# Deeper prefetch ring for the up-projection reload, and overlapped work around the final product scale

A Trainium2 kernel in raw Bass, reviewed for correctness before it was run.

## The reference

~~~python
import numpy as np
import jax
import jax.numpy as jnp
def _softmax(x, axis=-1):
    return jax.nn.softmax(x, axis=axis)
def _gelu(x):
    return jax.nn.gelu(x, approximate=True)
def _silu(x):
    return jax.nn.silu(x)
def _sigmoid(x):
    return jax.nn.sigmoid(x)
def _layernorm(x, axis=-1, eps=1e-05):
    m = jnp.mean(x, axis=axis, keepdims=True)
    v = jnp.var(x, axis=axis, keepdims=True)
    return (x - m) / jnp.sqrt(v + eps)
def _scatter_add(tgt, idx, src, axis=0):
    return tgt.at[idx].add(src)
def _segment_sum(src, seg, n):
    return jax.ops.segment_sum(src, seg, n)
kernel_name = 'mk_adaln_ffn_d1_seqx_r2_412dc3'
def setup_inputs(seed: int=0):
    np.random.seed(seed)
    _w = jnp.asarray
    def _rec_inputs():
        import jax
        import jax.numpy as jnp
        _rk = jax.random.key(seed)
        x = -0.0003929 + 0.9999 * jax.random.normal(jax.random.fold_in(_rk, 1), (32, 128, 512), jnp.float32)
        _lenS = 128 - jax.random.randint(jax.random.fold_in(_rk, 7), (32,), 0, max(1, 128 // 4) + 1, jnp.int32)
        _lenS2 = 128 - jax.random.randint(jax.random.fold_in(_rk, 8), (32,), 0, max(1, 128 // 4) + 1, jnp.int32)
        itok_B_0_63 = jax.random.randint(jax.random.fold_in(_rk, 11), (32,), 0, 64, jnp.int32)
        return (x, itok_B_0_63)
    x, itok_B_0_63 = _rec_inputs()
    def _L0_cond_setup():
        import jax, jax.numpy as jnp
        import numpy as np
        NUM_CATEGORIES = 64
        INPUT_DIM = 512
        HIDDEN_DIM = 512
        B = 128
        S = 64
        key = jax.random.key(seed)
        kx, kc, kw = jax.random.split(key, 3)
        x = jax.random.normal(kx, (B, S, INPUT_DIM), dtype=jnp.float32)
        cat_ids = jax.random.randint(kc, (B,), 0, NUM_CATEGORIES, dtype=jnp.int32)
        W = 0.02 * jax.random.normal(kw, (NUM_CATEGORIES, INPUT_DIM, HIDDEN_DIM), dtype=jnp.float32)
        b = jnp.zeros((NUM_CATEGORIES, HIDDEN_DIM), dtype=jnp.float32)
        return {'x': x, 'cat_ids': cat_ids, 'W': W, 'b': b}
    _L0_cond_all = _L0_cond_setup()
    _L0_cond_in = {k: v for k, v in _L0_cond_all.items() if k in ('W', 'b')}
    del _L0_cond_all
    def _L0_ffn_setup():
        import jax, jax.numpy as jnp
        import numpy as np
        BLOCK = 32
        W_BITS = 4
        ACT_BITS = 16
        def act_qdq(x):
            qmax = 2.0 ** (ACT_BITS - 1) - 1.0
            scale = jnp.maximum(jnp.max(jnp.abs(x)) / qmax, 1e-12)
            return jnp.clip(jnp.round(x / scale), -qmax - 1.0, qmax) * scale
        def fixed_qdq_u16(x):
            scale = 1.0 / 65536.0
            return jnp.clip(jnp.round(x / scale), 0.0, 65535.0) * scale
        def lpbq_dequant(w):
            O, I = w.shape
            qmax = 2.0 ** (W_BITS - 1) - 1.0
            wb = w.reshape(O, I // BLOCK, BLOCK)
            s = jnp.maximum(jnp.max(jnp.abs(wb), axis=-1, keepdims=True) / qmax, 1e-12)
            wq = jnp.clip(jnp.round(wb / s), -qmax - 1.0, qmax) * s
            return wq.reshape(O, I)
        key = jax.random.key(seed)
        k1, k2, k3, k4 = jax.random.split(key, 4)
        B, S, H, I = (2, 2048, 512, 1536)
        x = jax.random.normal(k1, (B, S, H), jnp.float32)
        w_gate = jax.random.normal(k2, (I, H), jnp.float32) * 0.02
        w_up = jax.random.normal(k3, (I, H), jnp.float32) * 0.02
        w_down = jax.random.normal(k4, (H, I), jnp.float32) * 0.02
        return {'x': x, 'w_gate': w_gate, 'w_up': w_up, 'w_down': w_down}
    _L0_ffn_all = _L0_ffn_setup()
    _L0_ffn_in = {k: v for k, v in _L0_ffn_all.items() if k in ('w_gate', 'w_up', 'w_down')}
    del _L0_ffn_all
    return {'x': x, 'itok_B_0_63': itok_B_0_63, 'L0_cond_W': _L0_cond_in['W'], 'L0_cond_b': _L0_cond_in['b'], 'L0_ffn_w_gate': _L0_ffn_in['w_gate'], 'L0_ffn_w_up': _L0_ffn_in['w_up'], 'L0_ffn_w_down': _L0_ffn_in['w_down']}
def reference(x, itok_B_0_63, L0_cond_W, L0_cond_b, L0_ffn_w_gate, L0_ffn_w_up, L0_ffn_w_down):
    import jax
    import jax.numpy as jnp
    def _L0_cond_ref(x, cat_ids, W, b):
        import jax, jax.numpy as jnp
        import numpy as np
        NUM_CATEGORIES = 64
        INPUT_DIM = 512
        HIDDEN_DIM = 512
        B = 128
        S = 64
        selected_W = W[cat_ids]
        selected_b = b[cat_ids]
        out = jnp.einsum('bsd,bdh->bsh', x, selected_W) + selected_b[:, None, :]
        return out
    def _L0_ffn_ref(x, w_gate, w_up, w_down):
        import jax, jax.numpy as jnp
        import numpy as np
        BLOCK = 32
        W_BITS = 4
        ACT_BITS = 16
        def act_qdq(x):
            qmax = 2.0 ** (ACT_BITS - 1) - 1.0
            scale = jnp.maximum(jnp.max(jnp.abs(x)) / qmax, 1e-12)
            return jnp.clip(jnp.round(x / scale), -qmax - 1.0, qmax) * scale
        def fixed_qdq_u16(x):
            scale = 1.0 / 65536.0
            return jnp.clip(jnp.round(x / scale), 0.0, 65535.0) * scale
        def lpbq_dequant(w):
            O, I = w.shape
            qmax = 2.0 ** (W_BITS - 1) - 1.0
            wb = w.reshape(O, I // BLOCK, BLOCK)
            s = jnp.maximum(jnp.max(jnp.abs(wb), axis=-1, keepdims=True) / qmax, 1e-12)
            wq = jnp.clip(jnp.round(wb / s), -qmax - 1.0, qmax) * s
            return wq.reshape(O, I)
        x = act_qdq(x)
        up = act_qdq(x @ lpbq_dequant(w_up).T)
        gate = act_qdq(x @ lpbq_dequant(w_gate).T)
        sig = fixed_qdq_u16(jax.nn.sigmoid(gate))
        gate = act_qdq(gate * sig)
        o = act_qdq(gate * up)
        return o @ lpbq_dequant(w_down).T
    x = x + _L0_ffn_ref(_L0_cond_ref(x, itok_B_0_63, L0_cond_W, L0_cond_b), L0_ffn_w_gate, L0_ffn_w_up, L0_ffn_w_down)
    return x
_drawn_inputs = setup_inputs
def setup_inputs(seed=0):
    import zlib
    import numpy as np
    out = dict(_drawn_inputs(seed))
    spreads = {'L0_cond_b': (0.0, 0.8)}
    factors = {'L0_cond_W': 3.134, 'L0_ffn_w_gate': 3.112, 'L0_ffn_w_up': 3.134, 'L0_ffn_w_down': 3.098}
    for name, (base, spread) in spreads.items():
        noise = np.random.default_rng([zlib.crc32(name.encode()), seed]).standard_normal(out[name].shape)
        drawn = base * np.exp(spread * noise) if base else spread * noise
        out[name] = jnp.asarray(drawn.astype(out[name].dtype))
    for name, factor in factors.items():
        out[name] = (out[name] * factor).astype(out[name].dtype)
    return out
~~~

## The kernel before

This version passed the check below.

Parts that the change does not touch are left out, as marked.

~~~python
from contextlib import ExitStack
import concourse.bass as bass
from concourse import mybir
B, S, H = 32, 128, 512
CATS = 64
INNER = 1536
BLOCK = 32
P = 128
CHUNK = 512
CHUNKS = B * S // CHUNK
BPC = CHUNK // S
KH = H // P
NT = INNER // P
ROW = NT * CHUNK
PIECE_TILES = 3
PIECE = PIECE_TILES * CHUNK
Q = NT // PIECE_TILES
PIECES = Q * CHUNKS
WCOLS = INNER * H // P
WBLOCKS = WCOLS // BLOCK
TILE_BLOCKS = 512 // BLOCK
SLICES = 3
WSLICES = WCOLS // 512
BANKS = 6
PASS1 = (6, 5, 6, 5, 6, 6, 0, 0)
LEAD = 8
RING = 4
SPILLED = 19
KEPT = PIECES - SPILLED
AHEAD = 6
PASS2 = {5: (0, 0, 3, 4), 6: (4, 4, 4, 4), 7: (4, 4, 1, 0)}
MSLOTS = 4
ACT_MAG = 3
TURNED = 7
ACT_QMAX = 32767.0
W_QMAX = 7.0
TINY = 1e-12
ROUND = 1.5 * 2.0 ** 23
ROUND32 = ROUND * 32
RMAX = bass.bass_isa.ReduceOp.max
def adaln_ffn(nc, x, cats, cond_w, cond_b, w_gate, w_up, w_down, out):
    f32, f16, i16 = mybir.dt.float32, mybir.dt.float16, mybir.dt.int16
    i32, u16, bf16 = mybir.dt.int32, mybir.dt.uint16, mybir.dt.bfloat16
    ALU, ACT, AX = mybir.AluOpType, mybir.ActivationFunctionType, mybir.AxisListType
    gate_dram = nc.dram_tensor("gate_scratch", (PIECES, P, PIECE), f32, kind="Internal").ap()
    up_dram = nc.dram_tensor("up_scratch", (PIECES, P, PIECE), f32, kind="Internal").ap()
    prod_dram = nc.dram_tensor("product_scratch", (SPILLED, P, PIECE), f32, kind="Internal").ap()
    ctx = ExitStack()
    with ctx:
        arena = ctx.enter_context(nc.sbuf_tensor("arena", [P, 207 * 1024], mybir.dt.uint8))
# ... lines 51 to 53 left out
        K = 1024
# ... lines 55 to 74 left out
        R = 144 * K
        wf = place("wf", R, [WSLICES, 512], f32)
        wparts = place("wparts", R + 24 * K, [WSLICES, 2, 512], f16)
        stage = place("stage", R + 36 * K, [2, PIECE_TILES, CHUNK], f32)
        gate_ring = place("gate_ring", R, [RING, PIECE], f32)
        sig = place("sig", R + 24 * K, [2, PIECE], f32)
        back_ring = place("back_ring", R, [AHEAD, PIECE], f32)
        cond_last = place("cond_last", R + 48 * K, [1, KH, CHUNK], f32)
        xq_last = place("xq_last", R + 48 * K, [1, KH, 2, CHUNK], f16)
        up_ring = place("up_ring", R, [AHEAD, PIECE], f32)
        umag = place("umag", 96 * K, [MSLOTS, PIECE], i16)
        junk = place("junk", 108 * K, [2, PIECE], bf16)
        o_even = place("o_even", 96 * K, [Q, 2, PIECE_TILES, CHUNK], f16)
        o_odd_head = place("o_odd_head", R + 44 * K, [Q // 2, 2, PIECE_TILES, CHUNK], f16)
        o_odd_tail = place("o_odd_tail", 0, [Q // 2, 2, PIECE_TILES, CHUNK], f16)
        gate_odd = place("gate_odd", R, [PIECE], f32)
        ocode = place("ocode", R + 6 * K, [2, PIECE], i16)
        sgn = place("sgn", R + 12 * K, [2, PIECE], i16)
        gate_even = place("gate_even", R + 30 * K, [PIECE], f32)
        x_res = place("x_res", R + 36 * K, [2, H], f32)
        y_out = place("y_out", R + 40 * K, [2, H], f32)
        C = R + 56 * K
# ... lines 97 to 108 left out
        NS = 48
# ... lines 110 to 112 left out
        def cond_chunk_at(i):
            last = isinstance(i, int) and i == CHUNKS - 1
            return cond_last[:, 0:1, :, :] if last else cond_head[:, bass.ds(i, 1), :, :]
        def xq_at(i, part):
            last = isinstance(i, int) and i == CHUNKS - 1
            return xq_last[:, 0:1, :, part, :] if last else xq_head[:, bass.ds(i, 1), :, part, :]
        def act_piece(n):
            return act_codes[:, bass.ds(n, 1), :].rearrange("p a n -> p (a n)")
        def gate_piece(j):
            return (j + LEAD) % PIECES
        def product_at(j):
            if j >= PIECES - RING:
                return gate_ring[:, j % RING, :]
            return prod_ring[:, j % RING, :] if j < SPILLED + RING else prod_kept[:, j - SPILLED - RING, :]
        def back_slot(k):
            return (k + RING) % AHEAD
        def up_slot(p):
            return (p + AHEAD - 1) % AHEAD
        def max_piece(k):
            return (k - 2) % PIECES if k < 2 else k if k < PIECES - 2 else k - PIECES + 2
        def up_again(q):
            return up_ring[:, up_slot(PIECES - 4 + q % 2), :]
        def gate_again(q):
            return (gate_odd if q % 2 else gate_even)[:, :]
        def o_slot(h, q):
            if h == 0:
                return o_even[:, q, :, :, :]
            return o_odd_head[:, q, :, :, :] if q < Q // 2 else o_odd_tail[:, q - Q // 2, :, :, :]
        def stored(n, side):
            return 16 * (PIECES // 2 * side + Q // 2 * (n // Q) + n % Q // 2 + 1)
        def mag_by_act(j):
            return j % ACT_MAG == 0
        def mags_to(j):
            return sum(mag_by_act(i) == mag_by_act(j) for i in range(j + 1))
        def due(count, at, of):
            return -(-(at + 1) * count // of) + -at * count // of
        names = iter(range(NS))
# ... lines 150 to 152 left out
        psum = [ctx.enter_context(nc.psum_tensor(f"bank{n}", [P, CHUNK], f32)) for n in range(6)]
        wt_bank = ctx.enter_context(nc.psum_tensor("wt_bank", [P, 2, KH, P], f16))
        bias_bank = ctx.enter_context(nc.psum_tensor("bias_bank", [P, 512], f32))
        def down_bank(h, r):
            if h == 0:
                return psum[r][:, :]
# ... lines 159 to 163 left out
        TURN_BANKS = (wt_bank, bias_bank, psum[5], psum[4], psum[3], psum[2])
# ... lines 165 to 169 left out
        def sem(name):
            return ctx.enter_context(nc.semaphore(name))
# ... lines 172 to 190 left out
        part_maxed = sem("part_maxed")
        stage_out = [sem(f"stage_out{n}") for n in range(2)]
        gate_in = [sem(f"gate_in{n}") for n in range(RING)]
        code_made, sig_made, sigq_made = sem("code_made"), sem("sig_made"), sem("sigq_made")
        neg_made, mag_vector, mag_scalar = sem("neg_made"), sem("mag_vector"), sem("mag_scalar")
        product_made = sem("product_made")
        product_out = [sem(f"product_out{n}") for n in range(RING)]
        back_in = [sem(f"back_in{n}") for n in range(AHEAD)]
        act_made = sem("act_made")
        up_in = [sem(f"up_in{n}") for n in range(AHEAD)]
        umag_made, max_used = sem("umag_made"), sem("max_used")
        up_again_in = [sem(f"up_again_in{n}") for n in range(2)]
        gate_again_in = [sem(f"gate_again_in{n}") for n in range(2)]
        sgn_made, signed_made = sem("sgn_made"), sem("signed_made")
        ucode_made, prod_used = sem("ucode_made"), sem("prod_used")
        ocode_made, ohigh_made, o_ready = sem("ocode_made"), sem("ohigh_made"), sem("o_ready")
        xres_in = [sem(f"xres_in{n}") for n in range(2)]
        y_out_done = [sem(f"y_out_done{n}") for n in range(2)]
        ky_made = sem("ky_made")
        out_done, y_made, piece_used = sem("out_done"), sem("y_made"), sem("piece_used")
        third_coded, third_high, third_ready = sem("third_coded"), sem("third_high"), sem("third_ready")
        part_max, all_max = sem("part_max"), sem("all_max")
        scalar_step, scale_ready = sem("scalar_step"), sem("scale_ready")
        pm = [scalar_column() for _ in range(8)]
        am = [scalar_column() for _ in range(8)]
        (WG, COND, WU, WD, GATE, ACTV, UP, PROD) = range(8)
        w_mul = [scalar_column() for _ in range(3)]
        w_div = [scalar_column() for _ in range(3)]
        s_x, k_x = scalar_column(), scalar_column()
        s_g, k_g, s_u, k_u = (scalar_column() for _ in range(4))
# ... lines 221 to 223 left out
        R_X, R_GATE, R_ACT, R_UP, R_PROD = 1, 2, 3, 4, 5
# ... lines 225 to 228 left out
        wf_down = wf[:, :, :].rearrange("p (m j) c -> p m (j c)", m=KH)
        def piece_rows(dram, n):
            return dram[bass.ds(n, 1), :, :].rearrange("a p n -> (a p) n")
        def held(eng, value):
# ... lines 233 to 237 left out
        def _(sp):
# ... lines 239 to 283 left out
            def load_gate(j):
                n = gate_piece(j)
                sp.wait_ge(stage_out[n % Q % 2], stored(n, 0))
                sp.dma_start(gate_ring[:, j % RING, :], piece_rows(gate_dram, n)).then_inc(gate_in[j % RING], 16)
            def store_product(j):
                sp.wait_ge(product_made, j + 1)
                sp.dma_start(piece_rows(prod_dram, j), prod_ring[:, j % RING, :]).then_inc(product_out[j % RING], 16)
            sp.wait_ge(w_low, 3 * WSLICES)
            for j in range(RING):
# ... lines 293 to 296 left out
                if 1 <= j <= SPILLED:
                    store_product(j - 1)
            for k in range(SPILLED):
                sp.wait_ge(product_out[k % RING], 16 * (k // RING) + 16)
                if k < AHEAD - RING:
                    sp.wait_ge(sigq_made, PIECES - AHEAD + RING + k + 1)
                else:
                    sp.wait_ge(act_made, KEPT + k - AHEAD + 1)
                sp.dma_start(back_ring[:, back_slot(k), :], piece_rows(prod_dram, k)).then_inc(back_in[back_slot(k)], 16)
            for p in range(PIECES - 2):
                n = max_piece(p + 2)
                if p < AHEAD:
                    sp.wait_ge(act_made, PIECES - AHEAD + p + 1)
                else:
                    sp.wait_ge(umag_made, 2 + p - AHEAD + 1)
                sp.wait_ge(stage_out[n % Q % 2], stored(n, 1))
                sp.dma_start(up_ring[:, up_slot(p), :], piece_rows(up_dram, n)).then_inc(up_in[up_slot(p)], 16)
            def load_gate_again(n, q):
                sp.dma_start(gate_again(q), piece_rows(gate_dram, n)).then_inc(gate_again_in[q % 2], 16)
            def load_again(n, q):
                sp.dma_start(up_again(q), piece_rows(up_dram, n)).then_inc(up_again_in[q % 2], 16)
                load_gate_again(n, q)
            def load_x(b, r):
                sp.dma_start(x_res[:, r % 2, :], x_flat[bass.ds(b, 1), :, :].rearrange("a s d -> (a s) d"))\
                    .then_inc(xres_in[r % 2], 16)
            for n in range(2):
                sp.wait_ge(umag_made, PIECES - AHEAD + n + 1)
                load_gate_again(n, n)
            for n in range(2):
                sp.wait_ge(stage_out[n], 16 * PIECES)
            for q in range(2):
                load_x(q, q)
            for n in range(Q + 1):
                sp.wait_ge(ucode_made, n + 1)
                sp.wait_ge(sgn_made, n + 1)
                load_again(n + 2, n)
            for n in range(Q + 1, 2 * Q + 1):
                sp.wait_ge(ucode_made, n + 1)
                sp.wait_ge(sgn_made, n + 1)
                load_again(n + 2, n)
            def finish_chunk(i, pairs_left, last):
                for r in range(BPC):
                    if r < pairs_left:
                        used = held(sp, Q * i + 2 * Q + r + 2)
                        sp.wait_ge(idx_in, 16)
                        sp.wait_ge(ucode_made, used)
                        sp.wait_ge(sgn_made, used)
                        load_again(Q * i + 2 * Q + r + 3, r + 1)
                    made = held(sp, BPC * i + r + 1)
# ... lines 346 to 366 left out
        def _(act):
# ... lines 368 to 370 left out
            def copy_xt(i, r, first):
# ... lines 372 to 375 left out
                nc.scalar.activation(xt[:, r % 2, :, :], psum[4 + r % 2][:, :].rearrange("p (k s) -> p k s", k=KH),
                                     ACT.Copy).then_inc(x_copied, 1)
            def high_part(w, n, slot, used):
                act.wait_ge(w_stepped, WSLICES * w + n + 1)
                if used:
                    act.wait_ge(wt_ready[slot], used)
                nc.scalar.activation(wparts[:, bass.ds(slot, 1), 0, :].rearrange("p a c -> p (a c)"),
                                     wf[:, bass.ds(n, 1), :].rearrange("p a c -> p (a c)"),
                                     ACT.Copy, scale=w_mul[w]).then_inc(w_high, 1)
            def copy_wt(n):
                act.wait_ge(w_turned, n + 1)
                nc.scalar.activation(wt_gate[:, :, :, n * P:(n + 1) * P], turn_bank(n), ACT.Copy).then_inc(w_copied, 1)
            def turn_wt(w, it, j):
                n = WSLICES * w + SLICES * it + j
                act.wait_ge(w_low, n + 1)
                for h in range(2):
                    if w == 1:
                        dst = wt_up[:, h, :, bass.ds((SLICES * it + j) * P, P)]
                    else:
                        dst = wt_down[:, h, 4 * j:4 * j + 4, bass.ds(it * P, P)]
                    act.dma_start(dst, wparts[:, j, h, :], transpose=True).then_inc(wt_ready[j], 16)
            def cond_chunk(i, first, weights=None):
                for r in range(BPC):
# ... lines 399 to 418 left out
            for n in range(2, TURNED):
                copy_wt(n)
            def copy_tile(i, n, first, dram, side):
                q, t = n // PIECE_TILES, NT * i + n
                done = 16 * (Q // 2) * i + 16 * (q // 2)
                if n % PIECE_TILES == 0 and (not first or q >= 2):
                    act.wait_ge(stage_out[q % 2], done)
                    act.wait_ge(piece_maxed, Q * i + q - 1)
                act.wait_ge(tile_done, t + 1)
                nc.scalar.activation(stage[:, q % 2, n % PIECE_TILES, :], psum[n % BANKS][:, :], ACT.Copy)\
                    .then_inc(tile_copied, 1)
                if n % PIECE_TILES == PIECE_TILES - 1:
                    act.wait_ge(tile_copied, t + 1)
                    act.dma_start(piece_rows(dram, Q * i + q - side * PIECES),
                                  stage[:, q % 2, :, :].rearrange("p t c -> p (t c)")).then_inc(stage_out[q % 2], 16)
            def gate_chunk(i, first, w, late):
                it = i if w == 1 else i - 4
                used = 32 * (KH * (w - 1) + it)
                for n in range(NT):
# ... lines 438 to 458 left out
            def gate_code(j):
                act.wait_ge(scale_ready, R_GATE)
                act.wait_ge(gate_in[j % RING], 16 * (j // RING) + 16)
                if j >= 2:
# ... lines 463 to 488 left out
                        sigmoid(j)
                        if mag_by_act(j):
                            code_magnitude(j)
                        j += 1
            assert j == PIECES
            def up_magnitude(k):
                if k < 2:
                    src = stage[:, k, :, :].rearrange("p t c -> p (t c)")
                else:
                    act.wait_ge(up_in[up_slot(k - 2)], 16 * ((k - 2) // AHEAD) + 16)
                    src = up_ring[:, up_slot(k - 2), :]
                if k >= MSLOTS:
                    act.wait_ge(max_used, k - MSLOTS + 1)
                nc.scalar.activation(umag[:, k % MSLOTS, :], src, ACT.Abs, scale=k_u).then_inc(umag_made, 1)
            act.wait_ge(scale_ready, R_UP)
            for k in range(PIECES):
                up_magnitude(k)
            def up_codes(i, first):
                for q in range(Q):
                    act.wait_ge(gate_again_in[q % 2], 32 * i + (16 if q < 2 else 32))
                    if not first or q >= 2:
                        act.wait_ge(signed_made, Q * i + q - 1)
                    nc.scalar.activation(sgn[:, q % 2, :], gate_again(q), ACT.Sign).then_inc(sgn_made, 1)
                    if not first or q >= 2:
                        act.wait_ge(up_again_in[q % 2], 32 * i + (0 if q < 2 else 16))
                    if not first or q >= 2:
                        act.wait_ge(o_ready, Q * i + q - 1)
                    nc.scalar.activation(ocode[:, q % 2, :], up_again(q), ACT.Copy, scale=k_u)\
                        .then_inc(ucode_made, 1)
            act.wait_ge(umag_made, PIECES)
            up_codes(0, True)
            with act.Fori(1, CHUNKS) as i:
                up_codes(i, False)
        @block.tensor
        def _(pe):
            pe.wait_ge(ident_made, 1)
            def turn_x(i, r, first):
                b = BPC * i + r
                pe.wait_ge(x_in[r], 16 * i + 16)
                if not first or r >= 2:
                    pe.wait_ge(x_copied, b - 1)
                for k in range(KH):
                    mm = nc.tensor.transpose(psum[4 + r % 2][:, k * S:(k + 1) * S],
                                             x_ring[:, r, k * P:(k + 1) * P], ident32[:, :])
                mm.then_inc(x_turned, 1)
            def cond_matmul(i, r, first, last=False):
                b = BPC * i + r
                pe.wait_ge(x_copied, b + 1)
                pe.wait_ge(w_in[r], 16 * i + 16)
                if not first:
                    pe.wait_ge(cond_copied, b - BPC + 1)
                if last:
                    pe.wait_ge(cond_copied, B - BPC + 1)
                for m in range(KH):
                    bank = psum[0] if last and m < KH // 2 else psum[r]
# ... lines 544 to 549 left out
            def turn_w(n):
                pe.wait_ge(w_low, n + 1)
                if n >= len(TURN_BANKS):
                    pe.wait_ge(w_copied, n - 5 if n < len(TURN_BANKS) + 2 else n - 1)
                elif TURN_BANKS[n] is psum[3]:
                    pe.wait_ge(cond_copied, B)
                elif TURN_BANKS[n] is psum[2]:
                    pe.wait_ge(cond_copied, B - 1)
                elif TURN_BANKS[n] is psum[4] or TURN_BANKS[n] is psum[5]:
                    pe.wait_ge(x_copied, B)
                for h in range(2):
                    for k in range(KH):
                        mm = nc.tensor.transpose(turn_bank(n)[:, h, k, :], wparts[:, n, h, k * P:(k + 1) * P], ident16[:, :])
                mm.then_inc(w_turned, 1)
            def cond_chunk(i, first, last):
                for r in range(BPC):
                    if r < BPC - 1:
# ... lines 567 to 570 left out
            turn_x(0, 0, True)
            pe.wait_ge(onehot_made, 1)
            for m in range(KH):
                mm = nc.tensor.matmul(bias_bank[:, m * B:(m + 1) * B], bias_rows[0:CATS, m * P:(m + 1) * P],
# ... lines 575 to 594 left out
            def gate_chunk(i):
                first = isinstance(i, int) and i == 0
                if not first:
                    pe.wait_ge(xq_ready, KH + i)
                for n in range(NT):
                    if first:
                        pe.wait_ge(w_copied, max(n + 1, len(TURN_BANKS) if n >= 2 else 0))
                    tile_matmul(i, i, n, wt_gate, first)
                    if first and n < WSLICES - TURNED:
                        turn_w(TURNED + n)
            pe.wait_ge(ident_made, 2)
            for n in range(TURNED):
                turn_w(n)
# ... lines 608 to 611 left out
            for j in range(SLICES):
                pe.wait_ge(wt_ready[j], 32 * KH)
            with pe.Fori(0, CHUNKS - 1) as i:
                for n in range(NT):
# ... lines 616 to 624 left out
            def first_piece():
                for t in range(PIECE_TILES):
                    if t < PIECE_TILES - 1:
                        pe.wait_ge(third_ready, t + 1)
                    else:
                        pe.wait_ge(o_ready, 1)
                    for r in range(BPC):
                        mm = down_tile(0, 0, r, t)
                mm.then_inc(piece_used, 1)
            def down_quarter(i, h, q, first):
                pe.wait_ge(o_ready, Q * i + q + 1)
                for r in range(BPC):
                    if q == 0 and not first:
                        pe.wait_ge(y_made, BPC * (i - 2) + r + 1)
                    for t in range(PIECE_TILES):
                        mm = down_tile(h, q, r, t)
                    if q == Q - 1:
                        mm.then_inc(out_done, 1)
                if q < Q - 1:
                    mm.then_inc(piece_used, 1)
            for j in range(SLICES):
                pe.wait_ge(wt_ready[j], 64 * KH)
            pe.wait_ge(tile_copied, 2 * NT * CHUNKS)
            for h in range(2):
                for q in range(Q):
                    if h == 0 and q == 0:
                        first_piece()
                    else:
                        down_quarter(h, h, q, True)
            with pe.Fori(1, CHUNKS // 2) as pair:
                for h in range(2):
                    for q in range(Q):
                        down_quarter(2 * pair + h, h, q, False)
        @block.vector
        def _(dve):
            steps = [0]
            def link(ins):
                steps[0] += 1
                ins.then_inc(scalar_step, 1)
                dve.wait_ge(scalar_step, steps[0])
            V = nc.vector
# ... lines 666 to 685 left out
            def weight_steps(w, which):
                link(V.tensor_scalar(wstep[:, w, :], wstep[:, w, :], 1.0 / W_QMAX, TINY, ALU.mult, ALU.max))
                link(V.reciprocal(wrecip[:, w, :], wstep[:, w, :]))
                V.tensor_reduce(pm[which], wstep[:, w, :], AX.X, ALU.max).then_inc(part_max, 1)
            def weight_scale(w, which):
                dve.wait_ge(all_max, which + 1)
# ... lines 692 to 697 left out
                steps[0] += 1
                V.tensor_scalar(div_i, tmp[2].bitcast(i32), 23, None, ALU.logical_shift_left).then_inc(scalar_step, 1)
                dve.wait_ge(scalar_step, steps[0])
                V.tensor_copy(tmp[0], am[which]).then_inc(wscale_ready, 1)
            def blocks(a, w, n):
                return a[:, w, bass.ds(n * TILE_BLOCKS, TILE_BLOCKS)].unsqueeze(2).to_broadcast([P, TILE_BLOCKS, BLOCK])
# ... lines 704 to 760 left out
            with dve.Fori(5, CHUNKS - 1) as i:
                cond_chunk(i, 0)
            def last_max(at, cols, ks=slice(0, KH)):
                link(V.tensor_reduce(cond_max[:, at:at + 1], cond_last[:, 0, ks, cols], AX.XY, ALU.max,
                                     apply_absolute_value=True))
# ... lines 766 to 772 left out
            for half in range(2):
# ... lines 774 to 786 left out
                last_max(CHUNKS + half, slice(old, CHUNK), ks)
            V.tensor_reduce(pm[COND], cond_max[:, :], AX.X, ALU.max).then_inc(part_max, 1)
            dve.wait_ge(all_max, COND + 1)
            link(V.tensor_scalar(s_x, am[COND], 1.0 / ACT_QMAX, TINY, ALU.mult, ALU.max))
            V.reciprocal(k_x, s_x).then_inc(kx_made, 1)
            dve.wait_ge(kx_made, 1)
            def split_codes(i, k=None):
# ... lines 794 to 797 left out
                V.tensor_scalar(high, code, ROUND32, ROUND32, ALU.add, ALU.subtract).then_inc(xhigh_made, 1)
                dve.wait_ge(xhigh_made, count)
                V.tensor_tensor(low, code, high, ALU.subtract).then_inc(xq_ready, 1)
                dve.wait_ge(xq_ready, count)
            def x_codes(i):
                whole = cond_chunk_at(i).rearrange("p a k s -> p (a k s)")
                V.tensor_scalar(xcode[:, :], whole, k_x, None, ALU.mult).then_inc(xcode_made, 1)
                dve.wait_ge(xcode_made, i + 1)
                split_codes(i)
            def piece_max(i, q, side):
                dve.wait_ge(tile_copied, NT * (CHUNKS * side + i) + PIECE_TILES * (q + 1))
                V.tensor_reduce(tile_max[:, side, bass.ds(Q * i + q, 1)], stage[:, q % 2, :, :].rearrange("p t c -> p (t c)"),
                                AX.X, ALU.max, apply_absolute_value=True).then_inc(piece_maxed, 1)
            def last_piece_max(side):
                for n, (a, b) in enumerate(((0, PIECE_TILES - 1), (PIECE_TILES - 1, PIECE_TILES))):
                    dve.wait_ge(tile_copied, NT * CHUNKS * (side + 1) - PIECE_TILES + b)
                    V.tensor_reduce(tile_max[:, side, PIECES - 1 + n:PIECES + n],
                                    stage[:, 1, a:b, :].rearrange("p t c -> p (t c)"),
                                    AX.X, ALU.max, apply_absolute_value=True)\
                        .then_inc(piece_maxed if n else part_maxed, 1)
            def down_blocks(i):
                dve.wait_ge(wdown_tile_in, 16 * i + 16)
                V.tensor_reduce(wstep[:, 2, bass.ds(i * (WBLOCKS // KH), WBLOCKS // KH)],
                                wd_tile[:, :].rearrange("p (g e) -> p g e", e=BLOCK),
                                AX.X, ALU.max, apply_absolute_value=True).then_inc(wdown_maxed, 1)
            def gate_chunk(i, w):
                it = i if w == 1 else i - 4
# ... lines 825 to 837 left out
            def late_chunk(i, w, which):
# ... lines 839 to 852 left out
                if w == 1:
                    down_blocks(i)
            V.tensor_scalar(xcode[:, 0:CHUNK], cond_head[:, 0, 0, :], k_x, None, ALU.mult).then_inc(xcode_made, 1)
            dve.wait_ge(xcode_made, 1)
            for k in range(KH):
                if k:
                    dve.wait_ge(xcode_scalar, k)
                split_codes(0, k)
            V.tensor_copy(tmp[0], s_x).then_inc(wdown_maxed, 1)
            x_codes(1)
            dve.wait_ge(wup_in, 16)
# ... lines 864 to 889 left out
            steps[0] += 1
            V.tensor_copy(tmp[0], tmp[2]).then_inc(scalar_step, 1)
            dve.wait_ge(scalar_step, steps[0])
            V.tensor_copy(tmp[1], s_x).then_inc(scale_ready, 1)
            step_from_max(GATE, tile_max[:, 0, :], tmp[2], s_g, k_g)
            def code_magnitude(j):
                dve.wait_ge(code_made, j + 1)
                if j >= 2:
                    dve.wait_ge(product_made, j - 1)
                V.tensor_scalar(cmag[:, j % 2, :], code[:, j % 2, :], -1.0, None, ALU.mult).then_inc(neg_made, 1)
                dve.wait_ge(neg_made, mags_to(j))
                V.tensor_tensor(cmag[:, j % 2, :], code[:, j % 2, :], cmag[:, j % 2, :], ALU.max).then_inc(mag_vector, 1)
            def max_step(j):
                dve.wait_ge(sig_made, j + 1)
# ... lines 904 to 913 left out
                if SPILLED + RING <= j < PIECES - RING:
                    at = j - SPILLED - RING
                    dve.wait_ge(tile_done, NT * (CHUNKS + -(-(6 * at + 6) // 8)))
                V.tensor_tensor_reduce(product_at(j), cmag[:, j % 2, :], sigq[:, :], 1.0, 0.0, ALU.mult, ALU.max,
                                       p_max[:, j:j + 1]).then_inc(product_made, 1)
            def act_step(m):
                n = gate_piece((SPILLED + m) % PIECES)
                used = -(-(3 * (n + 1) - 24) // 8)
                if used > 0 and 3 * n < 80:
                    dve.wait_ge(tile_done, NT * (CHUNKS + min(used, CHUNKS - 1)))
                if m >= RING:
                    dve.wait_ge(act_made, m - 2)
                if m < KEPT:
                    src = product_at(SPILLED + m)
                else:
                    k = m - KEPT
                    dve.wait_ge(back_in[back_slot(k)], 16 * (k // AHEAD) + 16)
                    src = back_ring[:, back_slot(k), :]
                V.tensor_scalar(act_piece(n), src, k_p, None, ALU.mult).then_inc(act_made, 1)
            j = m = 0
            waiting = 0
            for c in range(CHUNKS):
                for n in range(NT):
                    q = n // PIECE_TILES
                    if n % PIECE_TILES == PIECE_TILES - 1:
                        for _ in range(PASS2[c][q] if c in PASS2 else 0):
                            act_step(m)
                            m += 1
                        if c == CHUNKS - 1 and q == Q - 1:
                            last_piece_max(1)
                        else:
                            piece_max(c, q, 1)
                    if waiting:
                        max_step(j)
                        j += 1
                        waiting = 0
                        if j == PIECES:
                            dve.wait_ge(product_made, PIECES)
                            link(V.tensor_scalar(c_p, s_g, 1.0 / 65536.0, None, ALU.mult))
                            step_from_max(ACTV, p_max[:, :], c_p, s_p, k_p)
                            dve.wait_ge(scale_ready, R_ACT)
                    if j < PIECES and due(PASS1[c], n, NT):
                        waiting = 1
            assert m == PIECES
            dve.wait_ge(part_maxed, 2)
            dve.wait_ge(piece_maxed, 2 * PIECES)
            link(V.tensor_scalar(tmp[2], s_x, w_div[1], None, ALU.mult))
            step_from_max(UP, tile_max[:, 1, :], tmp[2], s_u, k_u)
            dve.wait_ge(act_made, PIECES)
            def product_max(k):
                dve.wait_ge(umag_made, k + 1)
                if k >= 2:
                    dve.wait_ge(max_used, k - 1)
                V.tensor_tensor_reduce(junk[:, k % 2, :], act_piece(max_piece(k)), umag[:, k % MSLOTS, :], 1.0, 0.0,
                                       ALU.mult, ALU.max, o_max[:, k:k + 1]).then_inc(max_used, 1)
            for k in range(PIECES):
                product_max(k)
            dve.wait_ge(max_used, PIECES)
            link(V.tensor_scalar(c_o, s_p, s_u, None, ALU.mult))
            def signed_up(i, q):
                dve.wait_ge(ucode_made, Q * i + q + 1)
                dve.wait_ge(sgn_made, Q * i + q + 1)
                V.tensor_tensor(ocode[:, q % 2, :], ocode[:, q % 2, :], sgn[:, q % 2, :], ALU.mult).then_inc(signed_made, 1)
            step_from_max(PROD, o_max[:, :], c_o, s_o, k_o, lambda: signed_up(0, 0))
            dve.wait_ge(scale_ready, R_PROD)
            def first_codes():
                dve.wait_ge(signed_made, 1)
                for t in range(PIECE_TILES):
                    cols, last = slice(t * CHUNK, (t + 1) * CHUNK), t == PIECE_TILES - 1
                    high, low = (o_slot(0, 0)[:, part, t, :] for part in range(2))
                    V.scalar_tensor_tensor(out=ocode[:, 0, cols], in0=act_codes[:, 0, cols], scalar=k_o,
                                           in1=ocode[:, 0, cols], op0=ALU.mult, op1=ALU.mult)\
                        .then_inc(prod_used if last else third_coded, 1)
                    dve.wait_ge(prod_used if last else third_coded, 1 if last else t + 1)
                    V.tensor_scalar(high, ocode[:, 0, cols], ROUND32, ROUND32, ALU.add, ALU.subtract)\
                        .then_inc(ohigh_made if last else third_high, 1)
                    dve.wait_ge(ohigh_made if last else third_high, 1 if last else t + 1)
                    V.tensor_tensor(low, ocode[:, 0, cols], high, ALU.subtract)\
                        .then_inc(o_ready if last else third_ready, 1)
                signed_up(0, 1)
                V.tensor_scalar(k_y, s_o, w_div[2], None, ALU.mult).then_inc(ky_made, 1)
            def product_codes(i, q, h, first, last=False):
                n = Q * i + q
                high, low = (o_slot(h, q)[:, part, :, :].rearrange("p t c -> p (t c)") for part in range(2))
                if not (last and q == Q - 1):
                    signed_up(i + (q + 1) // Q, (q + 1) % Q)
                dve.wait_ge(signed_made, n + 1)
                V.scalar_tensor_tensor(out=ocode[:, q % 2, :], in0=act_piece(n), scalar=k_o, in1=ocode[:, q % 2, :],
                                       op0=ALU.mult, op1=ALU.mult).then_inc(prod_used, 1)
                dve.wait_ge(prod_used, n + 1)
                if not first and q < Q - 1:
# ... lines 1005 to 1009 left out
                dve.wait_ge(ohigh_made, n + 1)
                V.tensor_tensor(low, ocode[:, q % 2, :], high, ALU.subtract).then_inc(o_ready, 1)
            def finish_tile(i, r, h, first):
                dve.wait_ge(out_done, BPC * i + r + 1)
# ... lines 1014 to 1016 left out
                V.scalar_tensor_tensor(out=y_out[:, r % 2, :], in0=down_bank(h, r), scalar=k_y, in1=x_res[:, r % 2, :],
                                       op0=ALU.mult, op1=ALU.add).then_inc(y_made, 1)
            for h in range(2):
                for q in range(Q):
# ... lines 1021 to 1024 left out
            dve.wait_ge(ky_made, 1)
            def down_pair(pair, first, last):
                for h in range(2):
                    i = 2 * pair + h
# ... lines 1029 to 1038 left out
_INS = ['x', 'itok_B_0_63', 'L0_cond_W', 'L0_cond_b', 'L0_ffn_w_gate', 'L0_ffn_w_up', 'L0_ffn_w_down']
_OUTS = [((B, S, H), 'float32')]
def kernel(**inputs):
# ... lines 1042 to 1047 left out
    for name in _INS:
        a = _np.ascontiguousarray(inputs[name])
        arrays[f"in_{name}_dram"] = a
        args.append(nc.dram_tensor(f"in_{name}_dram", a.shape, _mybir.dt.from_np(a.dtype), kind="ExternalInput").ap())
    for i, (shape, dtype) in enumerate(_OUTS):
        dt = _mybir.dt.from_np(_np.dtype(dtype))
        args.append(nc.dram_tensor(f"out_{i}_dram", shape, dt, kind="ExternalOutput").ap())
# ... lines 1055 to 1059 left out
~~~

## The change

The change widens the reload ring for the up pieces from six to nine slots, reusing the staging buffers and the last-chunk code buffer, with a `UP_SLOTS` table that gives each load its place. It starts the first piece's sign and up code on the scalar engine before the last two magnitudes, and signs that piece in thirds so the vector engine reaches the down matmuls sooner. The last up tile's maximum is taken straight from PSUM. The tensor engine runs a few matmuls early so that its clock is up when the real ones begin.

~~~diff
--- before.py
+++ after.py
@@ -31,8 +31,11 @@
 PASS2 = {5: (0, 0, 3, 4), 6: (4, 4, 4, 4), 7: (4, 4, 1, 0)}
 MSLOTS = 4
 ACT_MAG = 3
 TURNED = 7
+UP_SLOTS = (5, 0, 1, 2, 3, 4, 8, 6, 7, 5, 0, 1, 2, 3, 4, 8, 6, 7, 5, 0, 1, 2, 3, 4, 8, 6, 7, 1, 3, 4)
+EVEN_AT, ODD_AT = 18, 19
+WARM = 11
 ACT_QMAX = 32767.0
 W_QMAX = 7.0
 TINY = 1e-12
 ROUND = 1.5 * 2.0 ** 23
@@ -81,8 +84,9 @@
         back_ring = place("back_ring", R, [AHEAD, PIECE], f32)
         cond_last = place("cond_last", R + 48 * K, [1, KH, CHUNK], f32)
         xq_last = place("xq_last", R + 48 * K, [1, KH, 2, CHUNK], f16)
         up_ring = place("up_ring", R, [AHEAD, PIECE], f32)
+        up_extra = place("up_extra", R + 36 * K, [3, PIECE], f32)
         umag = place("umag", 96 * K, [MSLOTS, PIECE], i16)
         junk = place("junk", 108 * K, [2, PIECE], bf16)
         o_even = place("o_even", 96 * K, [Q, 2, PIECE_TILES, CHUNK], f16)
         o_odd_head = place("o_odd_head", R + 44 * K, [Q // 2, 2, PIECE_TILES, CHUNK], f16)
@@ -125,14 +129,19 @@
                 return gate_ring[:, j % RING, :]
             return prod_ring[:, j % RING, :] if j < SPILLED + RING else prod_kept[:, j - SPILLED - RING, :]
         def back_slot(k):
             return (k + RING) % AHEAD
-        def up_slot(p):
-            return (p + AHEAD - 1) % AHEAD
+        def up_place(p):
+            slot = UP_SLOTS[p]
+            return up_ring[:, slot, :] if slot < AHEAD else up_extra[:, slot - AHEAD, :]
+        def up_before(p):
+            return max((i for i in range(p) if UP_SLOTS[i] == UP_SLOTS[p]), default=None)
+        def up_count(p):
+            return 16 * UP_SLOTS[:p + 1].count(UP_SLOTS[p])
         def max_piece(k):
             return (k - 2) % PIECES if k < 2 else k if k < PIECES - 2 else k - PIECES + 2
         def up_again(q):
-            return up_ring[:, up_slot(PIECES - 4 + q % 2), :]
+            return up_place(PIECES - 4 + q % 2)
         def gate_again(q):
             return (gate_odd if q % 2 else gate_even)[:, :]
         def o_slot(h, q):
             if h == 0:
@@ -196,9 +205,9 @@
         product_made = sem("product_made")
         product_out = [sem(f"product_out{n}") for n in range(RING)]
         back_in = [sem(f"back_in{n}") for n in range(AHEAD)]
         act_made = sem("act_made")
-        up_in = [sem(f"up_in{n}") for n in range(AHEAD)]
+        up_in = [sem(f"up_in{n}") for n in range(AHEAD + 3)]
         umag_made, max_used = sem("umag_made"), sem("max_used")
         up_again_in = [sem(f"up_again_in{n}") for n in range(2)]
         gate_again_in = [sem(f"gate_again_in{n}") for n in range(2)]
         sgn_made, signed_made = sem("sgn_made"), sem("signed_made")
@@ -207,9 +216,10 @@
         xres_in = [sem(f"xres_in{n}") for n in range(2)]
         y_out_done = [sem(f"y_out_done{n}") for n in range(2)]
         ky_made = sem("ky_made")
         out_done, y_made, piece_used = sem("out_done"), sem("y_made"), sem("piece_used")
-        third_coded, third_high, third_ready = sem("third_coded"), sem("third_high"), sem("third_ready")
+        third_signed, third_coded = sem("third_signed"), sem("third_coded")
+        third_high, third_ready = sem("third_high"), sem("third_ready")
         part_max, all_max = sem("part_max"), sem("all_max")
         scalar_step, scale_ready = sem("scalar_step"), sem("scale_ready")
         pm = [scalar_column() for _ in range(8)]
         am = [scalar_column() for _ in range(8)]
@@ -302,29 +312,37 @@
                     sp.wait_ge(sigq_made, PIECES - AHEAD + RING + k + 1)
                 else:
                     sp.wait_ge(act_made, KEPT + k - AHEAD + 1)
                 sp.dma_start(back_ring[:, back_slot(k), :], piece_rows(prod_dram, k)).then_inc(back_in[back_slot(k)], 16)
-            for p in range(PIECES - 2):
-                n = max_piece(p + 2)
+            def load_up(p):
+                n, before = max_piece(p + 2), up_before(p)
                 if p < AHEAD:
                     sp.wait_ge(act_made, PIECES - AHEAD + p + 1)
+                elif before is not None:
+                    sp.wait_ge(umag_made, before + 3)
+                elif UP_SLOTS[p] == AHEAD + 2:
+                    sp.wait_ge(tile_done, 2 * NT * CHUNKS)
                 else:
-                    sp.wait_ge(umag_made, 2 + p - AHEAD + 1)
+                    sp.wait_ge(umag_made, UP_SLOTS[p] - AHEAD + 1)
+                    sp.wait_ge(stage_out[UP_SLOTS[p] - AHEAD], 16 * PIECES)
                 sp.wait_ge(stage_out[n % Q % 2], stored(n, 1))
-                sp.dma_start(up_ring[:, up_slot(p), :], piece_rows(up_dram, n)).then_inc(up_in[up_slot(p)], 16)
+                sp.dma_start(up_place(p), piece_rows(up_dram, n)).then_inc(up_in[UP_SLOTS[p]], 16)
             def load_gate_again(n, q):
                 sp.dma_start(gate_again(q), piece_rows(gate_dram, n)).then_inc(gate_again_in[q % 2], 16)
             def load_again(n, q):
                 sp.dma_start(up_again(q), piece_rows(up_dram, n)).then_inc(up_again_in[q % 2], 16)
                 load_gate_again(n, q)
             def load_x(b, r):
                 sp.dma_start(x_res[:, r % 2, :], x_flat[bass.ds(b, 1), :, :].rearrange("a s d -> (a s) d"))\
                     .then_inc(xres_in[r % 2], 16)
-            for n in range(2):
-                sp.wait_ge(umag_made, PIECES - AHEAD + n + 1)
-                load_gate_again(n, n)
-            for n in range(2):
-                sp.wait_ge(stage_out[n], 16 * PIECES)
+            for p in range(PIECES - 2):
+                load_up(p)
+                if p == PIECES - 6:
+                    sp.wait_ge(umag_made, EVEN_AT + 3)
+                    load_gate_again(0, 0)
+            sp.wait_ge(umag_made, ODD_AT + 3)
+            load_gate_again(1, 1)
+            sp.wait_ge(umag_made, PIECES - 2)
             for q in range(2):
                 load_x(q, q)
             for n in range(Q + 1):
                 sp.wait_ge(ucode_made, n + 1)
@@ -424,8 +442,10 @@
                 if n % PIECE_TILES == 0 and (not first or q >= 2):
                     act.wait_ge(stage_out[q % 2], done)
                     act.wait_ge(piece_maxed, Q * i + q - 1)
                 act.wait_ge(tile_done, t + 1)
+                if t == 2 * NT * CHUNKS - 1:
+                    act.wait_ge(piece_maxed, 2 * PIECES)
                 nc.scalar.activation(stage[:, q % 2, n % PIECE_TILES, :], psum[n % BANKS][:, :], ACT.Copy)\
                     .then_inc(tile_copied, 1)
                 if n % PIECE_TILES == PIECE_TILES - 1:
                     act.wait_ge(tile_copied, t + 1)
@@ -494,18 +514,20 @@
             def up_magnitude(k):
                 if k < 2:
                     src = stage[:, k, :, :].rearrange("p t c -> p (t c)")
                 else:
-                    act.wait_ge(up_in[up_slot(k - 2)], 16 * ((k - 2) // AHEAD) + 16)
-                    src = up_ring[:, up_slot(k - 2), :]
+                    act.wait_ge(up_in[UP_SLOTS[k - 2]], up_count(k - 2))
+                    src = up_place(k - 2)
                 if k >= MSLOTS:
                     act.wait_ge(max_used, k - MSLOTS + 1)
                 nc.scalar.activation(umag[:, k % MSLOTS, :], src, ACT.Abs, scale=k_u).then_inc(umag_made, 1)
-            act.wait_ge(scale_ready, R_UP)
-            for k in range(PIECES):
-                up_magnitude(k)
+            def first_up_codes():
+                act.wait_ge(gate_again_in[0], 16)
+                nc.scalar.activation(sgn[:, 0, :], gate_again(0), ACT.Sign).then_inc(sgn_made, 1)
+                act.wait_ge(up_in[UP_SLOTS[PIECES - 4]], up_count(PIECES - 4))
+                nc.scalar.activation(ocode[:, 0, :], up_again(0), ACT.Copy, scale=k_u).then_inc(ucode_made, 1)
             def up_codes(i, first):
-                for q in range(Q):
+                for q in range(1 if first else 0, Q):
                     act.wait_ge(gate_again_in[q % 2], 32 * i + (16 if q < 2 else 32))
                     if not first or q >= 2:
                         act.wait_ge(signed_made, Q * i + q - 1)
                     nc.scalar.activation(sgn[:, q % 2, :], gate_again(q), ACT.Sign).then_inc(sgn_made, 1)
@@ -514,8 +536,15 @@
                     if not first or q >= 2:
                         act.wait_ge(o_ready, Q * i + q - 1)
                     nc.scalar.activation(ocode[:, q % 2, :], up_again(q), ACT.Copy, scale=k_u)\
                         .then_inc(ucode_made, 1)
+            act.wait_ge(scale_ready, R_UP)
+            for k in range(PIECES - 2):
+                up_magnitude(k)
+            act.wait_ge(umag_made, PIECES - 2)
+            first_up_codes()
+            for k in range(PIECES - 2, PIECES):
+                up_magnitude(k)
             act.wait_ge(umag_made, PIECES)
             up_codes(0, True)
             with act.Fori(1, CHUNKS) as i:
                 up_codes(i, False)
@@ -644,8 +673,11 @@
                     mm.then_inc(piece_used, 1)
             for j in range(SLICES):
                 pe.wait_ge(wt_ready[j], 64 * KH)
             pe.wait_ge(tile_copied, 2 * NT * CHUNKS)
+            pe.wait_ge(max_used, PIECES - 1)
+            for n in range(WARM):
+                nc.tensor.matmul(down_bank(1, 1), wt_down[:, 0, n, 0:P], wt_down[:, 0, n, :], start=True, stop=True)
             for h in range(2):
                 for q in range(Q):
                     if h == 0 and q == 0:
                         first_piece()
@@ -809,11 +841,15 @@
                 V.tensor_reduce(tile_max[:, side, bass.ds(Q * i + q, 1)], stage[:, q % 2, :, :].rearrange("p t c -> p (t c)"),
                                 AX.X, ALU.max, apply_absolute_value=True).then_inc(piece_maxed, 1)
             def last_piece_max(side):
                 for n, (a, b) in enumerate(((0, PIECE_TILES - 1), (PIECE_TILES - 1, PIECE_TILES))):
-                    dve.wait_ge(tile_copied, NT * CHUNKS * (side + 1) - PIECE_TILES + b)
-                    V.tensor_reduce(tile_max[:, side, PIECES - 1 + n:PIECES + n],
-                                    stage[:, 1, a:b, :].rearrange("p t c -> p (t c)"),
+                    if n and side:
+                        dve.wait_ge(tile_done, 2 * NT * CHUNKS)
+                        part = psum[(NT - 1) % BANKS][:, :]
+                    else:
+                        dve.wait_ge(tile_copied, NT * CHUNKS * (side + 1) - PIECE_TILES + b)
+                        part = stage[:, 1, a:b, :].rearrange("p t c -> p (t c)")
+                    V.tensor_reduce(tile_max[:, side, PIECES - 1 + n:PIECES + n], part,
                                     AX.X, ALU.max, apply_absolute_value=True)\
                         .then_inc(piece_maxed if n else part_maxed, 1)
             def down_blocks(i):
                 dve.wait_ge(wdown_tile_in, 16 * i + 16)
@@ -939,8 +975,9 @@
                         for _ in range(PASS2[c][q] if c in PASS2 else 0):
                             act_step(m)
                             m += 1
                         if c == CHUNKS - 1 and q == Q - 1:
+                            link(V.tensor_scalar(tmp[2], s_x, w_div[1], None, ALU.mult))
                             last_piece_max(1)
                         else:
                             piece_max(c, q, 1)
                     if waiting:
@@ -956,32 +993,40 @@
                         waiting = 1
             assert m == PIECES
             dve.wait_ge(part_maxed, 2)
             dve.wait_ge(piece_maxed, 2 * PIECES)
-            link(V.tensor_scalar(tmp[2], s_x, w_div[1], None, ALU.mult))
             step_from_max(UP, tile_max[:, 1, :], tmp[2], s_u, k_u)
             dve.wait_ge(act_made, PIECES)
             def product_max(k):
                 dve.wait_ge(umag_made, k + 1)
                 if k >= 2:
                     dve.wait_ge(max_used, k - 1)
                 V.tensor_tensor_reduce(junk[:, k % 2, :], act_piece(max_piece(k)), umag[:, k % MSLOTS, :], 1.0, 0.0,
                                        ALU.mult, ALU.max, o_max[:, k:k + 1]).then_inc(max_used, 1)
+            link(V.tensor_scalar(c_o, s_p, s_u, None, ALU.mult))
             for k in range(PIECES):
                 product_max(k)
             dve.wait_ge(max_used, PIECES)
-            link(V.tensor_scalar(c_o, s_p, s_u, None, ALU.mult))
             def signed_up(i, q):
                 dve.wait_ge(ucode_made, Q * i + q + 1)
                 dve.wait_ge(sgn_made, Q * i + q + 1)
                 V.tensor_tensor(ocode[:, q % 2, :], ocode[:, q % 2, :], sgn[:, q % 2, :], ALU.mult).then_inc(signed_made, 1)
-            step_from_max(PROD, o_max[:, :], c_o, s_o, k_o, lambda: signed_up(0, 0))
+            def signed_third(t):
+                cols = slice(t * CHUNK, (t + 1) * CHUNK)
+                if t == 0:
+                    dve.wait_ge(ucode_made, 1)
+                    dve.wait_ge(sgn_made, 1)
+                V.tensor_tensor(ocode[:, 0, cols], ocode[:, 0, cols], sgn[:, 0, cols], ALU.mult)\
+                    .then_inc(signed_made if t == PIECE_TILES - 1 else third_signed, 1)
+            step_from_max(PROD, o_max[:, :], c_o, s_o, k_o, lambda: signed_third(0))
             dve.wait_ge(scale_ready, R_PROD)
             def first_codes():
-                dve.wait_ge(signed_made, 1)
                 for t in range(PIECE_TILES):
                     cols, last = slice(t * CHUNK, (t + 1) * CHUNK), t == PIECE_TILES - 1
                     high, low = (o_slot(0, 0)[:, part, t, :] for part in range(2))
+                    if t:
+                        signed_third(t)
+                    dve.wait_ge(signed_made if last else third_signed, 1 if last else t + 1)
                     V.scalar_tensor_tensor(out=ocode[:, 0, cols], in0=act_codes[:, 0, cols], scalar=k_o,
                                            in1=ocode[:, 0, cols], op0=ALU.mult, op1=ALU.mult)\
                         .then_inc(prod_used if last else third_coded, 1)
                     dve.wait_ge(prod_used if last else third_coded, 1 if last else t + 1)
~~~

## The check

The check is the build for the chip, then a run in the instruction-level simulator with its race detector on. The run must end, and the outputs must be finite and agree with the reference within bounds. The ways it can end:

A. it passes
B. a data race: two accesses to the same memory (SBUF, PSUM or DRAM) that nothing orders, a PSUM bank conflict among them
C. a semaphore race: a wait that different increments can meet, or an increment or clear that is not ordered with a wait and can change what the wait sees
D. deadlock or hang: instructions wait on each other for ever, whether the build finds the cycle, the simulator stops, or the run times out
E. NaN or inf turns up in an output or on the way
F. wrong values: finite, but they differ from the reference by more than the check allows
G. a read of memory that was never written or still holds another tile's data, or an access out of bounds
H. the build refuses the kernel: no space, an operand or instruction that the hardware rules do not allow, or a check of the builder such as low-precision accumulation
I. the chip stops the program with an error

## The review, before the run

**Ring slots and overlays.** `UP_SLOTS` has 30 entries, one per `p` in `range(PIECES - 2)`. Slots 0–5 are `up_ring` (R to R+36K). Slots 6 and 7 lie exactly on `stage[0]` and `stage[1]`. Slot 8 is R+48K to R+54K, over `cond_last` and `xq_last`.
- First use of slots 0–5 keeps the old `act_made` waits, and the slots still match the last six `back_ring` slots (5,0,1,2,3,4).
- Slot 8 (p=6) waits `tile_done` 192, after every projection matmul that reads `xq_last`.
- Slots 6 and 7 (p=7, 8) wait `umag_made` 1 and 2 and `stage_out` 512. That is 32 stores of 16 per side of `stage`, so all of them. The vector engine's maxima precede `R_UP`, which precedes `umag_made`.
- Reuse waits `umag_made >= before + 3`. Piece `before` is magnitude k = before+2, so the count is exact.
- `up_count(28)` and `up_count(29)` are 64, for four loads each of slots 3 and 4.

**Gate and x reloads.** Slot 5 is last used at p=18 and slot 0 at p=19, so the waits for 21 and 22 are right for `gate_even` and `gate_odd`. `x_res` lies on slot 6, last used at p=25 (count 28), and the code waits for 30.

**First codes on ACT.** `ocode` lies on slot 1 (last p=27, k=29) and `sgn` on slot 2 (last p=21). `act.wait_ge(umag_made, PIECES - 2)` covers both.

**Reload of `up_again(0)`: least trust.** `up_again(0)` is `up_place(28)`, slot 3 at R+18K. It has two ACT readers: the `ocode` copy in `first_up_codes`, and `up_magnitude(30)`, whose `src = up_place(k - 2)` is also `up_place(28)`.
- Before the change every magnitude preceded every code, so `ucode_made >= 1` implied that both reads were done.
- Now `first_up_codes()` runs first and raises `sgn_made` and `ucode_made` to 1. Only afterwards does ACT issue `up_magnitude(30)`, which may first sit on `max_used >= 27`.
- SP's last magnitude wait is `sp.wait_ge(umag_made, PIECES - 2)`, which is 30. At n=0 it then waits only `ucode_made >= 1` and `sgn_made >= 1`, and runs `load_again(2, 0)`. That DMA writes up piece 2 into slot 3.
- Ordering that write after magnitude 30 needs `umag_made >= 31`, which SP never waits for here. No route through the vector engine supplies it.

This is an unordered DMA write against an ACT read of the whole 6 KiB slot. Short timing might still leave piece 0's data intact for the read, but nothing guarantees it. `load_again(3, 1)` is safe: `ucode_made >= 2` follows `act.wait_ge(umag_made, PIECES)`.

**Last tile from PSUM.** Tile 191 is in `psum[5]`. The vector engine waits `tile_copied` 191 and `tile_done` 192, then reads the bank. ACT copies it only after `piece_maxed` 64, which is 32 per side. The skill's PSUM page counts two engines reading one bank as a collision, and this wait prevents it. There is no cycle. `tmp[2]` is set earlier, with no visible writer in between.

**The test `t == 2 * NT * CHUNKS - 1`.** It lacks the `isinstance(i, int)` guard used elsewhere. If a loop register's `==` gave a truthy object in the first pass, ACT would wait for 64 maxima and hang. The hidden callers leave a small doubt.

**Thirds.** `third_signed` reaches 2 and `signed_made` gets its 1 from the last third. The earlier thirds are waited for before the last is issued, so ACT's reuse of `sgn[0]` is ordered.

**Warm-up matmuls.** They wait for `wt_ready`, `tile_copied` 192 and `max_used` 31. Indices 0–10 fit 12 tiles, and the output is overwritten later by a fresh group.

**Deadlock over magnitudes.** Loads 27–29 need counts 23, 25 and 26, all reached before ACT waits for p=28.

**Numerics.** The formulas are unchanged. Only the order and the source of one maximum move.

Chances: A 7%, B 79%, C 2%, D 6%, E 1%, F 2%, G 1%, H 2%, I 0%.

Forecast: B

## The result

The version failed with a data race.

~~~text
RaceCondition: Single-core race (core 0)
WRITE(up_ring_77) without proper synchronization with prior op READ(up_ring_77) which is Activation instruction #497, but this WRITE is only synchronized with Activation instructions through #496. The current op is SDMA packets on HWDGE queue of SP (qSPDynamicHW) engines 0,1,2,3,4,5,6,7,8,9,10,11,12,13,14,15 (#182 on engine 0).
Prior Instruction I-2342 : ACT Activation wait:S[max_used]>=27 out=[dt.int16@umag_79_set+3072:[[6144, 128], [1, 1536]]] in=[dt.float32@up_ring_77_set+4608:[[9216, 128], [1, 1536]], 0, dt.float32@scal_102_set+27:[[48, 128], [1, 1]], 0] func=ActivationFunctionType.Abs  update:S[umag_made]++1
Current Instruction I-770 :  SP DMACopy wait:S[sgn_made]>=1 out=[dt.float32@up_ring_77_set+4608:[[9216, 128], [1, 1536]]] in=[dt.float32@up_scratch_set+393216:[[1536, 128], [1, 1536]]] queue=qSPDynamicHW mode=Copy oob_is_err=True cce_op=AluOpType.bypass single_packet=False ant_dge_precooked=True  update:S[up_again_in0]+=16
~~~

## The repair

A later version passed the same check. Against the failing version:

~~~diff
--- before.py
+++ after.py
@@ -339,18 +339,19 @@
                 if p == PIECES - 6:
                     sp.wait_ge(umag_made, EVEN_AT + 3)
                     load_gate_again(0, 0)
             sp.wait_ge(umag_made, ODD_AT + 3)
             load_gate_again(1, 1)
             sp.wait_ge(umag_made, PIECES - 2)
             for q in range(2):
                 load_x(q, q)
             for n in range(Q + 1):
+                sp.wait_ge(umag_made, PIECES - 1 if n == 0 else PIECES)
                 sp.wait_ge(ucode_made, n + 1)
                 sp.wait_ge(sgn_made, n + 1)
                 load_again(n + 2, n)
             for n in range(Q + 1, 2 * Q + 1):
                 sp.wait_ge(ucode_made, n + 1)
                 sp.wait_ge(sgn_made, n + 1)
                 load_again(n + 2, n)
             def finish_chunk(i, pairs_left, last):
                 for r in range(BPC):
~~~

## Why

**The lines.** Slot 3 of `up_ring` has two readers on ACT at the end of the magnitude pass. `up_again(0)` is `up_place(PIECES - 4)`, that is `up_place(28)`, and `UP_SLOTS[28]` is 3. The `Copy` in `first_up_codes` reads it. `up_magnitude(30)` also reads it, because its `src = up_place(k - 2)` is again `up_place(28)`. Both want up piece 0, since `max_piece(30)` is 0.

The old code ran all 32 magnitudes, waited `act.wait_ge(umag_made, PIECES)`, and only then made codes. So `ucode_made >= 1` implied that both reads had ended. The change runs magnitudes 0 to 29, then `first_up_codes()`, then magnitudes 30 and 31. From then on the first count of `ucode_made` covers, of these two reads, only the `Copy`.

**The order of events.**
- SP's last magnitude wait before the reloads is `sp.wait_ge(umag_made, PIECES - 2)`, which is 30.
- At n=0 it waits for `ucode_made` 1 and `sgn_made` 1, then runs `load_again(n + 2, n)`, whose first DMA writes up piece 2 into `up_again(0)`.
- ACT raises both counts in `first_up_codes`. Only after that does it issue magnitude 30, which may itself wait for `max_used >= 27`.
- The missing fact is `umag_made >= 31`.

**The message agrees.**
- The address `up_ring_77_set+4608` is 3 × 1536, so slot 3.
- The read writes `umag_79_set+3072`, slot 2, which is 30 % 4. It waits for `max_used` 27, which is 30 − 4 + 1. It is magnitude 30.
- The write reads `up_scratch_set+393216`, which is 2 × 128 × 1536, so piece 2. It updates `up_again_in0`. It is `load_again(2, 0)`.
- The write is ordered only "through #496" while the read is #497. The ACT instruction before magnitude 30 in code order is the `Copy` that raises `ucode_made`.

**The repair.** Its one new line is `sp.wait_ge(umag_made, PIECES - 1 if n == 0 else PIECES)`. At n=0 it asks for 31, the count that magnitude 30 makes when it completes, so the DMA is issued after the read. This removes the hazard itself and does more than quiet the detector.

It cannot lock up. All loads for magnitudes 30 and 31 are issued earlier in SP's order, and their waits for `max_used` 27 and 28 are met by maxima that need magnitudes no later than 27, so neither magnitude waits for a reload of the codes.

For n of 1 and more the line asks for 32. By the code that part looks redundant. `ucode_made >= 2` comes from `up_codes(0, True)`, which follows `act.wait_ge(umag_made, PIECES)`, so `load_again(3, 1)` into slot 4 was already ordered after magnitude 31. No run of a repair with the wait at n=0 alone is shown.

**Lines with no part in it.** The repair leaves the following as they were, and the repaired version passed:
- the nine-slot table as such, and the reuse waits in `load_up`;
- the warm-up matmuls;
- the last tile's maximum from PSUM;
- the signing in thirds.

**Not settled.** The detector reports a missing order. The message does not say whether the DMA's bytes would have landed before magnitude 30 had read them, nor what the outputs would have been.

## On a chip

It could do harm: the Trainium skill's page "Trainium Architecture — The Big Picture" says that engines run independently and are ordered only by semaphores, and here none orders the DMA after the read. If the write landed first or midway, magnitude 30 would read up piece 2 in place of all or part of up piece 0, and the maximum that sets the product scale could come out wrong but finite. No run shown tells how often the timing would allow it.

## The review in hindsight

The review forecast B and named the very pair that the tool reported: magnitude 30 on ACT and `load_again(2, 0)` on SP, over slot 3.

The deciding step was to list every reader of `up_place(28)` and to ask what `ucode_made >= 1` proves after the reordering: "Before the change every magnitude preceded every code, so `ucode_made >= 1` implied that both reads were done." It then put a number on the gap, that SP needs `umag_made >= 31` and had waited only for 30. That is the count which the repair adds at n=0.

It also held `load_again(3, 1)` to be safe because `ucode_made >= 2` follows the wait for all the magnitudes. The code bears this out, although the repair adds a wait there too. No real flaw shows in the review.

## What to carry to other kernels

When work is moved earlier on one engine, list every wait elsewhere on the semaphore that this work raises, and ask which earlier instructions that count used to vouch for. A count that once meant "everything before this is done" loses that meaning for whatever now comes after it. Where one buffer has two readers, the refill must be ordered after both reads in the new code order, and a count raised by one of them has to be checked for whether it still vouches for the other.
